# A change to a kernel

A Trainium2 kernel in raw Bass. Each change is traced through the code before it is run; then its result is given, and at the end why.

## The kernel

This version passes the check below. Parts that the changes do not touch are left out, as marked.

~~~python
import concourse.bass as bass
from concourse import mybir
from contextlib import ExitStack
COPIES = "CCCCDABDABDABDABCDABCDABCDABCD"
LIST_PARTS = ((0, 16, 0, 5, 3, 4), (0, 16, 1, 16, 4, 4), (0, 16, 0, 18, 4, 3), (0, 8, 1, 0, 1, 4), (8, 8, 1, 4, 3, 4))
LAYER0_TILES = (0, 1, 2, 3, 4)
MATES = 104
def field_of(copy):
    return 8 * "ABCD".index(COPIES[copy // 8]) + copy % 8
def cin_tower_kernel(nc, dense_t, ids, table, first_row, w_top1, b_top1, w_top2, b_top2, w_top3,
                     w0_in, w0_swapped_in, w1_in, w2_in, y_out):
    fp32, i32 = mybir.dt.float32, mybir.dt.int32
    ALU, ACT = mybir.AluOpType, mybir.ActivationFunctionType
    P = 128
    _, PERIODS, GATHERS = ids.shape
    FIELDS = len(first_row)
    EMB = table.shape[1]
    HID = w1_in.shape[2]
    CTX, BATCH = dense_t.shape
    TOP1, TOP2 = w_top1.shape[1], w_top2.shape[1]
    BT = BATCH // PERIODS
    HALF = 512
    PART = HALF // 2
    N = 2 * HALF
    DH = EMB // 2
    QUAD = P // FIELDS
    EMBS = 2
    TILES = FIELDS // QUAD
    STEPS = 2 * TILES
    UNITS = 2
    QUADS = TILES // UNITS
    SUBS = 2 * PERIODS
# ... lines 33 to 58 stand in the diff
        return [(*stream, half, u) for half in range(2) for u in range(UNITS) for stream in (a, b)]
    MADE = [unit for j in range(SUBS) for unit in vector_units(j)]
    def made(layer, s, half, u):
        return MADE.index((layer, s, half, u)) + 1
    def pairs_of(j, half, u):
        return 2 * UNITS * j + UNITS * half + u + 1
# ... lines 65 to 86 stand in the diff
                (19, 1): (1, 0), (21, 1): (1, 1), (23, 1): (1, 2), (25, 1): (1, 3),
                (27, 1): (2, 0), (29, 0): (2, 1), (29, 2): (2, 2), (30, 0): (2, 3),
                (30, 1): (3, 0)}
    def top1_stages(g):
        return 2 if TOWER[g][1] == 4 else 1
    def stages(g):
# ... lines 93 to 102 stand in the diff
        if value > 0:
            eng.wait_ge(sem, value)
    with ExitStack() as ctx:
        def sb(name, shape, dt=fp32):
# ... lines 107 to 109 left out
        def sem(name):
            return ctx.enter_context(nc.semaphore(name))
# ... lines 112 to 121 left out
        ident = sb("ident", [P, P])
        idx = sb("idx", [P, PERIODS, GATHERS], i32)
        emb = [sb(f"emb{n}", [P, GATHERS * EMB]) for n in range(EMBS)]
        rows = sb("rows", [P, BUFFERS * TILES, N])
        mates = sb("mates", [P, N])
        prod0 = sb("prod0", [P, RING0, N])
        prod = sb("prod", [P, RING, QUADS, HALF])
        base = prod0[:, 0, 0:GATHERS].bitcast(i32)
        zin12 = [sb(f"zin12{n}", [P, N]) for n in range(2)]
        zin3 = sb("zin3", [P, N])
        za = sb("za", [P, BATCH])
        zb_field = sb("zb_field", [P, N])
        zb, field = zb_field[0:HID + CTX, :], zb_field[FIELD:FIELD + FIELDS, :]
        zc = [sb(f"zc{n}", [P, BT]) for n in range(2)]
        h1 = sb("h1", [P, TOP1 // P, 4 * BT])
# ... lines 137 to 142 stand in the diff
        acc = [ps(f"acc{n}", [P, HALF]) for n in "ab"]
# ... lines 144 to 149 stand in the diff
        s_top, s_ctx = sem("s_top"), sem("s_ctx")
# ... lines 151 to 160 stand in the diff
        s_x1 = [sem(f"s_x1{n}") for n in "ab"]
        s_x2 = [sem(f"s_x2{n}") for n in "ab"]
        s_z1, s_z2, s_z3 = sem("s_z1"), sem("s_z2"), sem("s_z3")
        s_eight, s_half12, s_half3 = sem("s_eight"), sem("s_half12"), sem("s_half3")
        s_za, s_zb, s_zc = sem("s_za"), sem("s_zb"), sem("s_zc")
        s_tower, s_act, s_y = sem("s_tower"), sem("s_act"), sem("s_y")
        s_wide, s_ones = sem("s_wide"), sem("s_ones")
        s_last1, s_last_h1, s_last2 = sem("s_last1"), sem("s_last_h1"), sem("s_last2")
        s_last3, s_last_row, s_last_y = sem("s_last3"), sem("s_last_row"), sem("s_last_y")
        def tower_cols(g):
            first, count = TOWER[g]
            return slice(first * BT, (first + count) * BT)
        def y_of(g):
            at = tower_cols(g).start % TOP1
            return yv[:, at:at + TOWER[g][1] * BT]
        def third(p):
            upper = p % 2 if p < LAST - 1 else LAST - p
            return slice(upper * HID, (upper + 1) * HID)
        def sums_alone(s):
            return acc0 if s % 2 else acc[1]
        def last_group(g):
            return g == len(TOWER) - 1
        def top1_sums(g, j):
# ... lines 184 to 195 stand in the diff
                    to = bass.AP(field_dram.tensor, (q % LISTS * LENGTH + first * 8) * N,
                                 [[HALF, 2 * count], [step * 8 * N, times], [1, HALF]])
# ... lines 198 to 204 stand in the diff
                part = bass.AP(field_dram.tensor, (q % LISTS * LENGTH + MATES) * N, [[N, P], [1, N]])
                sp.dma_start(mates[:, :], part).then_inc(s_mates, 16)
            def spread_rows(q, t, count, done):
                part = bass.AP(field_dram.tensor, (q % LISTS * LENGTH + t) * N, [[N, P], [1, count * N]])
                to = slot(q, t)
                sp.dma_start(rows[:, to:to + count, :], part).then_inc(done, 16)
            def rows_in(q, g):
                t, count = GROUPS[g]
                if q >= BUFFERS:
                    sp.wait_ge(s_prod, made(2, 2 * (q - BUFFERS) + 1, 1, g))
                wait_for(sp, s_rows[g], (q - 1) * 16)
                spread_rows(q, t, count, s_rows[g])
            def y_send(g):
                if last_group(g):
                    sp.wait_ge(s_last_y, 1)
                else:
                    sp.wait_ge(s_act, stages_before(g + 1))
                sp.dma_start(y_out[tower_cols(g), :].rearrange("b o -> o b"), y_of(g)).then_inc(s_y, 16)
            sp.dma_start(idx[:, :, :], ids).then_inc(s_idx, 16)
            sp.dma_start(w0[:, :, :], w0_in).then_inc(s_w0, 16)
            sp.dma_start(w0_swapped, w0_swapped_in).then_inc(s_w0, 16)
            for w, w_in in ((w1, w1_in), (w2, w2_in)):
                sp.dma_start(w[:, :, :], w_in).then_inc(s_w12, 16)
            sp.dma_start(t1a[:, :], w_top1[0:P, :]).then_inc(s_top, 16)
            sp.dma_start(t1b[:, :], w_top1[P:, :]).then_inc(s_top, 16)
            sp.dma_start(t2[:, :, :], w_top2.rearrange("(t p) n -> p t n", p=P)).then_inc(s_top, 16)
            sp.dma_start(t3[:, :], w_top3.rearrange("(t p) o -> p (t o)", p=P),
                         allow_slow_non_contiguous=True).then_inc(s_top, 16)
            sp.dma_start(b1[:, :], b_top1.rearrange("(t p) -> p t", p=P),
                         allow_slow_non_contiguous=True).then_inc(s_top, 16)
# ... lines 235 to 244 stand in the diff
                for g in range(len(GROUPS)):
                    rows_in(q, g)
# ... lines 247 to 253 stand in the diff
            sp.wait_ge(s_y, 32)
            for g in range(2, len(TOWER)):
                y_send(g)
            sp.wait_ge(s_y, len(TOWER) * 16)
        @block.gpsimd
        def _(pool):
            nc.gpsimd.memset(ident[:, :], 0.0).then_inc(s_ident0, 1)
            pool.wait_ge(s_ident0, 1)
            nc.gpsimd.affine_select(out=ident[:, :], in_=ident[:, :], compare_op=ALU.not_equal, fill=1.0,
                                    base=0, pattern=[[-1, P]], channel_multiplier=1).then_inc(s_ident, 1)
            def gather(q, first, count):
                if q >= PERIODS:
                    return
                if first == 0:
                    wait_for(pool, s_turned, q - EMBS + 1)
                for j in range(first, first + count):
# ... lines 270 to 286 stand in the diff
                                        ALU.mult).then_inc(s_prod0p, 1)
            def add_halves(z, n, done):
                by_d = z.rearrange("k (b d) -> k b d", d=EMB)
                nc.gpsimd.tensor_tensor(by_d[:, :, 0:DH], by_d[:, :, 0:DH], by_d[:, :, DH:EMB], ALU.add).then_inc(s_eight, 1)
                pool.wait_ge(s_eight, n)
                nc.gpsimd.tensor_tensor(by_d[:, :, 0:QUAD], by_d[:, :, 0:QUAD], by_d[:, :, QUAD:DH], ALU.add).then_inc(done, 1)
            def halve12(p):
                pool.wait_ge(s_z1, p + 1)
                pool.wait_ge(s_z2, 2 * p + 2)
                add_halves(zin12[p % 2][:, :], p + p // 2 + 1, s_half12)
            def halve3(p):
                pool.wait_ge(s_z3, 2 * p + 2)
                if p == LAST - 1:
                    pool.wait_ge(s_half12, PERIODS)
                    add_halves(zin3[third(p), :], PERIODS + p // 2 + 1, s_half3)
# ... lines 302 to 319 stand in the diff
                gather(q + 2, 0, STRETCH)
                for k in range(3, L0):
                    product0(q, k)
                gather(q + 2, STRETCH, STRETCH)
                halve12(q - 2)
                gather(q + 2, 2 * STRETCH, STRETCH)
                if q % 2 == 1:
# ... lines 327 to 333 stand in the diff
        @block.vector
        def _(dve):
            for f, row in enumerate(first_row):
                part = slice(f // GATHERS * BT, (f // GATHERS + 1) * BT)
                last = nc.vector.memset(base[part, f % GATHERS:f % GATHERS + 1], row)
            last.then_inc(s_base, 1)
            dve.wait_ge(s_base, 1)
            dve.wait_ge(s_idx, 16)
            base_row = base.rearrange("q (o j) -> q o j", o=1).to_broadcast([P, PERIODS, GATHERS])
# ... lines 343 to 368 stand in the diff
                if u == 0:
# ... lines 370 to 379 stand in the diff
            def sum12(p):
                dve.wait_ge(s_half12, p + 1)
                sum_d(za[:, p * BT:(p + 1) * BT], zin12[p % 2], QUAD, s_za)
            def sum3(p):
                if p < LAST:
                    dve.wait_ge(s_half3, (p + 1) // 2 if p < LAST - 1 else PERIODS // 2)
                if p < LAST - 1:
                    wait_for(dve, s_zb, p - 3)
                    sum_d(zc[p // 2 % 2], zin3, QUAD, s_zc)
                elif p == LAST - 1:
                    wait_for(dve, s_zb, p - 2)
                    sum_d(zc[p // 2 % 2][third(p), :], zin3[third(p), :], QUAD, s_zc)
                else:
                    dve.wait_ge(s_z3, 2 * p + 2)
                    sum_d(zb[0:HID, p * BT:(p + 1) * BT], zin3[third(p), :], EMB, s_zb)
# ... lines 395 to 402 stand in the diff
                        if i == 5 and j == SUBS - 1:
# ... lines 404 to 412 stand in the diff
            nc.vector.scalar_tensor_tensor(w3_row, top2_last[:, 0:TOP2], 0.0, w3_row, ALU.max, ALU.mult,
                                           accum_out=y_last).then_inc(s_last3, 1)
# ... lines 415 to 423 stand in the diff
                    mm = nc.tensor.matmul(spread[part, d // QUAD * P:(d // QUAD + 1) * P], by_d[:, d, :], ident[:, :],
                                          start=True, stop=True)
                mm.then_inc(s_turned, 1)
            def contract(to, w, operand, first, last):
                for c in range(2):
                    mm = nc.tensor.matmul(to[c * HID:(c + 1) * HID, :], w, operand[:, c * HALF:(c + 1) * HALF],
                                          start=first, stop=last)
                return mm
            def keep_busy(to, times):
                for _ in range(times):
# ... lines 434 to 440 stand in the diff
                if k == 0:
                    wait_for(pe, s_x1[1], 2 * q)
                    wait_for(pe, s_z1, q)
# ... lines 444 to 454 stand in the diff
                                              prod[:, (made(layer, s, half, u) - 1) % RING, i, :],
                                              start=(step == 0), stop=(step == STEPS - 1))
                mm.then_inc(s_used, 1)
            def outer_alone(s, half, u):
                n = made(2, s, half, u) - 1
                pe.wait_ge(s_prod, n + 1)
                if (half, u) == (0, 0):
                    if s % 2 == 0:
                        pe.wait_ge(s_x2[1], SUBS - 1)
                    else:
                        pe.wait_ge(s_z1, PERIODS)
                for i in range(QUADS):
                    step = half * TILES + QUADS * u + i
                    for c in range(2):
                        mm = nc.tensor.matmul(sums_alone(s)[c * HID:(c + 1) * HID, 0:PART],
                                              w2[:, step, :], prod[:, n % RING, i, c * PART:(c + 1) * PART],
                                              start=(step == 0), stop=(step == STEPS - 1))
                mm.then_inc(s_used, 1)
            def tower_step(g, stage, fields):
                first, count = TOWER[g]
                width = count * BT
# ... lines 476 to 482 stand in the diff
                    pe.wait_ge(s_zb, first + count)
                    for j in range(parts):
                        nc.tensor.matmul(top1_sums(g, j), t1a[:, m[j]], za[:, cols], start=True, stop=False)
                        mm = nc.tensor.matmul(top1_sums(g, j), t1b[:, m[j]], zb[:, cols], start=False, stop=True)
                elif stage == top1_stages(g):
                    for j in range(TOP2 // P):
                        for k in range(TOP1 // P):
                            mm = nc.tensor.matmul(tower[:, j * width:(j + 1) * width], t2[:, k, j * P:(j + 1) * P],
                                                  h1[:, k, 0:width], start=(k == 0), stop=(k == TOP1 // P - 1))
                else:
                    for k in range(TOP2 // P):
                        mm = nc.tensor.matmul(tower[0:1, 0:width], t3[:, k:k + 1], h2[:, k, 0:width],
                                              start=(k == 0), stop=(k == TOP2 // P - 1))
                mm.then_inc(s_tower, 1)
            def last_tower(g, fields):
                first, count = TOWER[g]
                cols = tower_cols(g)
                m = [slice(j * P, (j + 1) * P) for j in range(TOP1 // P)]
                pe.wait_ge(s_za, first + count)
                pe.wait_ge(s_z2, SUBS)
                pe.wait_ge(s_z3, SUBS - 2)
# ... lines 504 to 506 left out
                pe.wait_ge(s_zb, first + count)
# ... lines 508 to 510 left out
                pe.wait_ge(s_z3, SUBS - 1)
                pe.wait_ge(s_wide, 32)
                pe.wait_ge(s_ones, 1)
                nc.tensor.matmul(top2_last[:, 0:TOP2], ones, b2_row, start=True, stop=False)
                for k in range(TOP1 // P):
                    pe.wait_ge(s_last_h1, k + 1)
                    mm = nc.tensor.matmul(top2_last[:, 0:TOP2], h1[:, k, 0:count * BT], t2[:, k, :], start=False,
                                          stop=(k == TOP1 // P - 1))
                mm.then_inc(s_last2, 1)
# ... lines 520 to 559 stand in the diff
        @block.scalar
# ... lines 561 to 567 stand in the diff
                    last = nc.scalar.activation(by_d[:, d, :, :, :], turned[d * FIELDS:(d + 1) * FIELDS, :, :, :], ACT.Copy)
                last.then_inc(s_field, 1)
            def relu_twice(to, src, done):
                for h in range(2):
                    last = nc.scalar.activation(to[h * HID:(h + 1) * HID, :], src, ACT.Relu)
                last.then_inc(done, 1)
            def relu_changed_over(to, src, done):
                for block in range(P // FIELDS):
                    of = (block + 1) % 2 * FIELDS
                    last = nc.scalar.activation(to[block * FIELDS:(block + 1) * FIELDS, :], src[of:of + FIELDS, :],
                                                ACT.Relu)
                last.then_inc(done, 1)
            def relu_by_d(to, src, c, count):
                by_d = to.rearrange("k (b d) -> k d b", d=EMB)
                return nc.scalar.activation(by_d[:, c * count:(c + 1) * count, :], src.rearrange("k (d b) -> k d b", b=BT),
                                            ACT.Relu)
            def layer0_of(s):
                return acc0[s % 2 * HID:(s % 2 + 1) * HID, :]
            def stream_of(layer, s):
                j = slot_of(layer, s)
                side = streams(j).index((layer, s))
# ... lines 589 to 595 stand in the diff
                else:
# ... lines 597 to 604 stand in the diff
                    relu_changed_over(x_of(2, s)[1], stream_of(1, s), s_x2[1])
            def z1(q):
                if q >= 2:
                    act.wait_ge(s_za, q - 1)
                for c in range(2):
                    last = relu_by_d(zin12[q % 2][0:HID, :], layer0_of(2 * q + c), c, DH)
                last.then_inc(s_z1, 1)
            def z2(s):
                act.wait_ge(s_used, taken(1, s, 1, UNITS - 1))
                relu_by_d(zin12[s // 2 % 2][HID:P, :], stream_of(1, s), s % 2, DH).then_inc(s_z2, 1)
            def z3(s):
                act.wait_ge(s_used, taken(2, s, 1, UNITS - 1))
                wait_for(act, s_zc, s // 4)
                if slot_of(2, s) < SUBS - 1:
                    last = relu_by_d(zin3[third(s // 2), :], stream_of(2, s), s % 2, DH)
                else:
                    for c in range(2):
                        last = relu_by_d(zin3[third(s // 2), :], sums_alone(s)[c * HID:(c + 1) * HID, 0:PART], s % 2 * 2 + c, DH // 2)
                last.then_inc(s_z3, 1)
            def zb_out(periods):
                act.wait_ge(s_zc, periods[-1] // 2 + 1)
                for p in periods:
                    nc.scalar.activation(zb[0:HID, p * BT:(p + 1) * BT], zc[p // 2 % 2][third(p), :],
                                         ACT.Copy).then_inc(s_zb, 1)
            def tower_step(g, stage):
# ... lines 630 to 639 left out
                elif stage == top1_stages(g):
                    for j in range(TOP2 // P):
                        done = nc.scalar.activation(h2[:, j, 0:width], tower[:, j * width:(j + 1) * width], ACT.Relu,
                                                    bias=b2[:, j:j + 1])
# ... lines 644 to 681 stand in the diff
                    input1(j + 2, 0)
                for i in range(4 * UNITS):
                    if (j, i) in TOWER_AT:
                        tower_step(*TOWER_AT[j, i])
            z3(SUBS - 2)
            zb_out([LAST - 1])
# ... lines 688 to 695 left out
            nc.scalar.activation(y_of(len(TOWER) - 1), y_row, ACT.Copy).then_inc(s_last_y, 1)
def kernel(**inputs):
# ... lines 698 to 703 left out
    fields = np.asarray(given["ids"]).shape[1]
# ... lines 705 to 736 left out
~~~

## The check

Each version is built for the chip and then run in the instruction-level simulator with its race detector on. The run must end, and the outputs must be finite and agree with the reference within bounds. A version can fail by a data race, a semaphore race, a deadlock, NaN or inf, wrong values, a read of memory that it has not written, or a refusal by the build. The simulator fills memory that was never written with NaN and refuses most reads of bytes that still belong to an earlier tile.

## Change 1, to the kernel above

~~~diff
--- before.py
+++ after.py
@@ -33,26 +33,29 @@
     L0 = len(LAYER0_TILES)
     RING0 = 5
     GROUPS = [(0, 4), (4, 4)]
-    FIRST = [(0, 2), (2, 2), (4, 1), (5, 3)]
+    PICKED = [MATES, 0, 1, 2, 3, 4, 5, 6, 7]
     BUFFERS = 3
     LISTS = 3
     RING = 5
     YV, FIELD = 96, 96
     LENGTH = 8 * len(COPIES)
     LAST = PERIODS - 1
+    EARLY = [[(1, 0), (1, 1)], [(2, 0), (2, 1)], [(1, 2), (1, 3)], [(2, 2), (2, 3)], [(1, 4), (1, 5)]]
     def streams(j):
-        if j == 0:
-            return [(1, 0), (1, 1)]
+        if j < len(EARLY):
+            return EARLY[j]
         if j == SUBS - 1:
             return [(2, j - 1), (2, j)]
         return [(1, j + 1), (2, j - 1)]
     def slot_of(layer, s):
-        return max(s - 1, 0) if layer == 1 else min(s + 1, SUBS - 1)
+        return next(j for j in range(SUBS) if (layer, s) in streams(j))
+    def feeds(j):
+        return j in (0, 2, 4)
     def vector_units(j):
         a, b = streams(j)
-        if 1 <= j < SUBS - 1:
+        if len(EARLY) < j < SUBS - 1:
             a, b = b, a
-        if j == 1:
+        if j in (1, 3, 5):
             return [(*stream, half, u) for half in range(2) for stream in (a, b) for u in range(UNITS)]
         if j == SUBS - 1:
             return [(*stream, half, u) for stream in (a, b) for half in range(2) for u in range(UNITS)]
@@ -65,22 +68,15 @@
     def taken(layer, s, half, u):
         j = slot_of(layer, s)
         return pairs_of(j, half, u) if j < SUBS - 1 else made(layer, s, half, u) - pairs_of(j, 0, 0) + 1
-    FIELDS_AT = {(0, 3): 2}
-    SUM0 = {}
+    FIELDS_AT = {(0, 0): 1, (0, 3): 2}
+    SUM0 = {(1, 1): [(k, 1) for k in range(L0)], (2, 3): [(k, 2) for k in range(L0)]}
     for q in range(3, PERIODS):
         FIELDS_AT[2 * q - 5, 3] = q
-    for q in range(2, PERIODS):
+    for q in range(3, PERIODS):
         SUM0[2 * q - 2, 0] = [(k, q) for k in range(3)]
         SUM0[2 * q - 2, 1] = [(k, q) for k in range(3, L0)]
     STRETCH = GATHERS // 4
-    def stretches(q):
-        if q < 2:
-            return [(0, GATHERS, 0)]
-        if q == 2:
-            return [(0, 9, 0), (9, 4, pairs_of(0, 0, 0)), (13, 3, pairs_of(0, 0, 1))]
-        if q == 3:
-            return [(0, 5, pairs_of(0, 1, 0)), (5, 5, pairs_of(0, 1, 1))]
-        return [(0, 5, 0), (5, 5, pairs_of(2, 1, 0)), (10, 6, pairs_of(3, 0, 0))]
+    SOON = 10
     Y_FIRST = 13
     TOWER = [(0, 4), (4, 4), (8, 4), (12, 2), (14, 2)]
     TOWER_AT = {(11, 1): (0, 0), (13, 1): (0, 1), (15, 1): (0, 2), (17, 1): (0, 3),
@@ -93,10 +89,10 @@
         return top1_stages(g) + 2
     def stages_before(g):
         return sum(stages(a) for a in range(g))
-    def on_vector(q):
-        return q < 2
+    def on_vector(q, k):
+        return q < 2 or q == 2 and k < 2
     def made_before(q, k, vector):
-        return sum(on_vector(a) == vector for a in range(q + 1) for b in range(L0) if (a, b) < (q, k))
+        return sum(on_vector(a, b) == vector for a in range(q + 1) for b in range(L0) if (a, b) < (q, k))
     def slot(q, t):
         return q % BUFFERS * TILES + t
     def wait_for(eng, sem, value):
@@ -137,6 +133,8 @@
         h2 = sb("h2", [P, TOP2 // P, 4 * BT])
         w3_row, b2_row = mates[:, 0:TOP2], mates[0:1, TOP2:2 * TOP2]
         ones, y_last = mates[0:1, HALF:HALF + P], mates[:, HALF + P:HALF + P + 1]
+        pick = h2[:, :, :].rearrange("p m b -> p (m b)")[:, 0:LENGTH]
+        field0 = zin12[1][:, 0:HALF]
         w0_swapped = h1[:, :, :].rearrange("p m b -> p (m b)")[:, 0:L0 * HID].rearrange("p (t k) -> p t k", k=HID)
         x1 = [ps(f"x1{n}", [P, HALF]) for n in "ab"]
         x2 = [ps(f"x2{n}", [P, HALF]) for n in "ab"]
@@ -144,6 +142,7 @@
         acc0 = ps("acc0", [P, HALF])
         spread = ps("spread", [P, HALF])
         tower = spread
+        picked_at = [x1, x2, acc, x1, x2, acc, acc, (x1[1], x2[1]), acc]
         top2_last, y_row = acc[1], x1[1][0:1, 0:P]
         field_dram = nc.dram_tensor("field_dram", [LISTS, LENGTH, N], fp32, kind="Internal").ap()
         s_w0, s_w0sum, s_w12 = sem("s_w0"), sem("s_w0sum"), sem("s_w12")
@@ -151,10 +150,12 @@
         s_idx, s_base, s_at = sem("s_idx"), sem("s_base"), sem("s_at")
         s_ident0, s_ident = sem("s_ident0"), sem("s_ident")
         s_gather = [sem(f"s_gather{n}") for n in range(EMBS)]
+        s_gather_late = sem("s_gather_late")
         s_turned, s_field, s_listed = sem("s_turned"), sem("s_field"), sem("s_listed")
         s_mates = sem("s_mates")
         s_rows = [sem(f"s_rows{g}") for g in range(len(GROUPS))]
-        s_first = [sem(f"s_first{t}") for t in range(len(FIRST))]
+        s_pick, s_picked, s_copied = sem("s_pick"), sem("s_picked"), sem("s_copied")
+        s_field0, s_field0v, s_matesv, s_part = sem("s_field0"), sem("s_field0v"), sem("s_matesv"), sem("s_part")
         s_prod0v, s_prod0p = sem("s_prod0v"), sem("s_prod0p")
         s_prod, s_used = sem("s_prod"), sem("s_used")
         s_l0 = sem("s_l0")
@@ -184,12 +185,21 @@
             width = TOWER[g][1] * BT
             return (x1[0], acc[0], *x2)[j][:, 0:width] if last_group(g) else tower[:, j * width:(j + 1) * width]
         def x_of(layer, s):
-            return x2 if (layer, s) == (1, 1) else x1 if layer == 1 or s == SUBS - 1 else x2
+            j = slot_of(layer, s)
+            if j < len(EARLY):
+                return x2 if s % 2 else x1
+            return x1 if layer == 1 or s == SUBS - 1 else x2
+        def ahead(layer, s):
+            return next(a for a in streams(slot_of(layer, s) - 1) if x_of(*a) is x_of(layer, s))
+        def turned_at(f, d):
+            return spread[d * FIELDS:(d + 1) * FIELDS, 0:2 * P].rearrange("q (g f b) -> q f g b", f=2, b=BT)[:, f, :, :]
+        def field0_at(f, d):
+            return field0[f * FIELDS:(f + 1) * FIELDS, :].rearrange("n (g d b) -> n d g b", d=QUAD, b=BT)[:, d, :, :]
         block = ctx.enter_context(nc.Block())
         @block.sync
         def _(sp):
             def list_fields(q):
-                sp.wait_ge(s_field, q + 1)
+                sp.wait_ge(s_field, q)
                 if q >= LISTS:
                     sp.wait_ge(s_prod, made(1, 2 * (q - LISTS), 0, UNITS - 1))
                 for j, count, half, first, step, times in LIST_PARTS:
@@ -198,7 +208,7 @@
                     part = bass.AP(zb_field[:, :].tensor, (FIELD + 2 * j) * N + half * HALF,
                                    [[N, 2 * count], [0, times], [1, HALF]])
                     sp.dma_start(to, part).then_inc(s_listed, 16)
-                sp.wait_ge(s_listed, (q + 1) * len(LIST_PARTS) * 16)
+                sp.wait_ge(s_listed, q * len(LIST_PARTS) * 16)
             def mates_in(q):
                 wait_for(sp, s_prod0v, made_before(q, 0, True))
                 wait_for(sp, s_prod0p, made_before(q, 0, False))
@@ -235,10 +245,6 @@
             sp.dma_start(b2[:, :], b_top2.rearrange("(t p) -> p t", p=P),
                          allow_slow_non_contiguous=True).then_inc(s_top, 16)
             sp.dma_start(zb[HID:HID + CTX, :], dense_t).then_inc(s_ctx, 16)
-            list_fields(0)
-            mates_in(0)
-            for g, (t, count) in enumerate(FIRST):
-                spread_rows(0, t, count, s_first[g])
             for q in range(1, PERIODS):
                 list_fields(q)
                 mates_in(q)
@@ -247,7 +253,7 @@
                 if q == Y_FIRST:
                     y_send(0)
                     sp.wait_ge(s_y, 16)
-            sp.wait_ge(s_prod0p, (PERIODS - 2) * L0)
+            sp.wait_ge(s_prod0p, made_before(LAST, L0, False))
             sp.dma_start(w3_row, bass.AP(w_top3.tensor, w_top3.offset, [[0, P], [1, TOP2]])).then_inc(s_wide, 16)
             sp.dma_start(b2_row, b_top2.rearrange("(o n) -> o n", o=1)).then_inc(s_wide, 16)
             y_send(1)
@@ -270,17 +276,14 @@
                     pool.indirect_dma_start(
                         out=emb[q % EMBS][:, j * EMB:(j + 1) * EMB], out_offset=None, in_=table,
                         in_offset=bass.IndirectOffsetOnAxis(ap=idx[:, q, j:j + 1], axis=0)
-                    ).then_inc(s_gather[q % EMBS], 16)
-            def gather_early(q):
-                for first, count, pairs in stretches(q):
-                    wait_for(pool, s_used, pairs)
-                    gather(q, first, count)
+                    ).then_inc(s_gather_late if q == 0 and j >= SOON else s_gather[q % EMBS], 16)
             def product0(q, k):
                 t = LAYER0_TILES[k]
-                if k == 0:
-                    pool.wait_ge(s_mates, (q + 1) * 16)
+                if k == 0 or on_vector(q, k - 1):
+                    pool.wait_ge(s_mates, q * 16)
+                    pool.wait_ge(s_rows[0], q * 16)
                 for g, (start, _) in enumerate(GROUPS):
-                    if t == start:
+                    if t == start and g > 0:
                         pool.wait_ge(s_rows[g], q * 16)
                 wait_for(pool, s_l0, q * L0 + k - RING0 + 1)
                 nc.gpsimd.tensor_tensor(prod0[:, (q * L0 + k) % RING0, :], rows[:, slot(q, t), :], mates[:, :],
@@ -302,18 +305,36 @@
                 else:
                     add_halves(zin3[:, :], p + p // 2 + 2, s_half3)
             pool.wait_ge(s_at, 1)
-            gather_early(0)
+            gather(0, 0, GATHERS)
+            gather(1, 0, 2)
             pool.wait_ge(s_turned, 1)
-            gather_early(1)
-            pool.wait_ge(s_l0, L0)
-            gather_early(2)
-            gather_early(3)
+            gather(1, 2, 4)
+            pool.wait_ge(s_picked, 4)
+            gather(1, 6, 5)
+            pool.wait_ge(s_l0, 3)
+            gather(1, 11, 5)
+            gather(2, 0, 5)
+            pool.wait_ge(s_used, pairs_of(0, 0, 0))
+            gather(2, 5, 4)
+            pool.wait_ge(s_used, pairs_of(0, 0, 1))
+            gather(2, 9, 4)
+            pool.wait_ge(s_used, pairs_of(0, 1, 0))
+            gather(2, 13, 3)
+            gather(3, 0, STRETCH)
             halve12(0)
-            gather(3, 10, 2)
+            gather(3, STRETCH, STRETCH)
+            pool.wait_ge(s_used, pairs_of(1, 0, 0))
+            gather(3, 2 * STRETCH, STRETCH)
+            pool.wait_ge(s_used, pairs_of(1, 0, 1))
             gather(3, 3 * STRETCH, STRETCH)
-            for k in range(L0):
+            gather(4, 0, STRETCH)
+            for k in range(2, L0):
                 product0(2, k)
-            gather_early(4)
+            gather(4, STRETCH, STRETCH)
+            pool.wait_ge(s_used, pairs_of(2, 0, 0))
+            gather(4, 2 * STRETCH, STRETCH)
+            pool.wait_ge(s_used, pairs_of(2, 0, 1))
+            gather(4, 3 * STRETCH, STRETCH)
             for q in range(3, PERIODS):
                 for k in range(3):
                     product0(q, k)
@@ -327,7 +348,7 @@
                     halve3(q - 2)
                 gather(q + 2, 3 * STRETCH, STRETCH)
             halve12(LAST - 1)
-            pool.wait_ge(s_prod0p, (PERIODS - 2) * L0)
+            pool.wait_ge(s_prod0p, made_before(LAST, L0, False))
             nc.gpsimd.memset(ones, 1.0).then_inc(s_ones, 1)
             halve12(LAST)
             halve3(LAST - 1)
@@ -343,26 +364,47 @@
             nc.vector.tensor_tensor(idx[:, :, :], idx[:, :, :], base_row, ALU.add).then_inc(s_at, 1)
             dve.wait_ge(s_w0, 32)
             nc.vector.tensor_tensor(w0[:, :, :], w0[:, :, :], w0_swapped, ALU.add).then_inc(s_w0sum, 1)
+            dve.wait_ge(s_ident, 1)
+            for c in range(2):
+                for j, count, half, first, step, times in LIST_PARTS:
+                    part = c * HID * P + c * HID + half * FIELDS + 2 * j + c
+                    ones_of = bass.AP(ident[:, :].tensor, part, [[P, HID], [0, times], [2, count]])
+                    to = bass.AP(h2[:, :, :].tensor, c * HID * TOP2 * 2 + 8 * first, [[TOP2 * 2, HID], [8 * step, times], [1, count]])
+                    last = nc.vector.tensor_scalar_max(to, ones_of, 0.0)
+            last.then_inc(s_pick, 1)
+            dve.wait_ge(s_turned, 1)
+            for d in (2, 3):
+                for f in range(2):
+                    last = nc.vector.tensor_copy(field0_at(f, d), turned_at(f, d))
+            last.then_inc(s_field0v, 1)
+            dve.wait_ge(s_field0v, 1)
+            dve.wait_ge(s_field0, 1)
+            nc.vector.tensor_copy(field0[HID:P, :], field0[0:HID, :]).then_inc(s_field0v, 1)
+            dve.wait_ge(s_picked, 1)
+            nc.vector.tensor_copy(mates[:, HALF:N], picked_at[0][1][:, :]).then_inc(s_matesv, 1)
             def rows_wait(q, t):
                 if q == 0:
-                    for g, (start, _) in enumerate(FIRST):
-                        if t == start:
-                            dve.wait_ge(s_first[g], 16)
+                    dve.wait_ge(s_copied, PICKED.index(t) + 1)
                 else:
                     for g, (start, _) in enumerate(GROUPS):
                         if t == start:
                             dve.wait_ge(s_rows[g], q * 16)
             def product0(q, k):
                 t = LAYER0_TILES[k]
-                if k == 0:
-                    dve.wait_ge(s_mates, (q + 1) * 16)
+                if (q, k) == (0, 0):
+                    dve.wait_ge(s_matesv, 1)
+                elif k == 0:
+                    dve.wait_ge(s_mates, q * 16)
                 rows_wait(q, t)
                 wait_for(dve, s_l0, q * L0 + k - RING0 + 1)
                 nc.vector.tensor_tensor(prod0[:, (q * L0 + k) % RING0, :], rows[:, slot(q, t), :], mates[:, :],
                                         ALU.mult).then_inc(s_prod0v, 1)
-            def outer(layer, s, half, u):
+            def outer(layer, s, half, u, part=None):
                 n = made(layer, s, half, u) - 1
                 q, c = s // 2, s % 2
+                if part == 1:
+                    outer_tiles(n, layer, s, half, u, QUADS // 2, QUADS // 2).then_inc(s_prod, 1)
+                    return
                 if (layer, half, c) == (1, 0, 0):
                     for t in range(QUADS * u, QUADS * (u + 1)):
                         rows_wait(q, t)
@@ -370,10 +412,15 @@
                     dve.wait_ge((s_x1 if layer == 1 else s_x2)[half], s + 1)
                 if n >= RING:
                     dve.wait_ge(s_used, taken(*MADE[n - RING]))
-                at = slot(q, QUADS * u)
-                xs = x_of(layer, s)[half][:, :].rearrange("q (o n) -> q o n", o=1).to_broadcast([P, QUADS, HALF])
-                nc.vector.tensor_tensor(prod[:, n % RING, :, :], rows[:, at:at + QUADS, c * HALF:(c + 1) * HALF], xs,
-                                        ALU.mult).then_inc(s_prod, 1)
+                if part == 0:
+                    outer_tiles(n, layer, s, half, u, 0, QUADS // 2).then_inc(s_part, 1)
+                else:
+                    outer_tiles(n, layer, s, half, u, 0, QUADS).then_inc(s_prod, 1)
+            def outer_tiles(n, layer, s, half, u, first, count):
+                c, at = s % 2, slot(s // 2, QUADS * u + first)
+                xs = x_of(layer, s)[half][:, :].rearrange("q (o n) -> q o n", o=1).to_broadcast([P, count, HALF])
+                return nc.vector.tensor_tensor(prod[:, n % RING, first:first + count, :],
+                                               rows[:, at:at + count, c * HALF:(c + 1) * HALF], xs, ALU.mult)
             def sum_d(to, z, count, done):
                 nc.vector.tensor_reduce(to[:, :], z[:, :].rearrange("k (b d) -> k b d", d=EMB)[:, :, 0:count],
                                         mybir.AxisListType.X, ALU.add).then_inc(done, 1)
@@ -395,8 +442,14 @@
             for k in range(L0):
                 product0(0, k)
             for j in range(SUBS):
-                for i, unit in enumerate(vector_units(j)):
-                    outer(*unit)
+                units = vector_units(j)
+                for i, unit in enumerate(units):
+                    if feeds(j) and i == len(units) - 2:
+                        for part in range(2):
+                            for last_unit in units[-2:]:
+                                outer(*last_unit, part)
+                    elif not feeds(j) or i < len(units) - 2:
+                        outer(*unit)
                     if j % 2 == 1:
                         if i == 2 and j > 1:
                             sum12(j // 2 - 1)
@@ -404,9 +457,12 @@
                             sum12(LAST)
                         if i == 6 and j > 1 and (j % 4 == 1 or j == SUBS - 1):
                             sum3(j // 2 - 1)
-                if j == 0:
-                    for k in range(L0):
-                        product0(1, k)
+                    if (j, i) == (1, 5):
+                        for k in range(L0):
+                            product0(1, k)
+                if j == 2:
+                    for k in range(2):
+                        product0(2, k)
             sum3(LAST)
             dve.wait_ge(s_wide, 32)
             dve.wait_ge(s_last2, 1)
@@ -415,9 +471,14 @@
         @block.tensor
         def _(pe):
             def turn_fields(q, towers):
-                wait_for(pe, s_field, q)
+                if q == 1:
+                    pe.wait_ge(s_field0, 1)
+                wait_for(pe, s_field, q - 1)
                 wait_for(pe, s_act, towers)
-                pe.wait_ge(s_gather[q % EMBS], (q // EMBS + 1) * GATHERS * 16)
+                if q == 0:
+                    pe.wait_ge(s_gather_late, (GATHERS - SOON) * 16)
+                else:
+                    pe.wait_ge(s_gather[q % EMBS], ((q // EMBS + 1) * GATHERS - (q + 1) % EMBS * (GATHERS - SOON)) * 16)
                 by_d = emb[q % EMBS][:, :].rearrange("b (n d) -> b d n", d=DH)
                 for d in range(DH):
                     part = slice(d % QUAD * FIELDS, (d % QUAD + 1) * FIELDS)
@@ -434,7 +495,7 @@
                     nc.tensor.matmul(to, w1[:, 0:2, :].rearrange("p s k -> p (s k)"),
                                      w2[:, 0:TILES, :].rearrange("p s k -> p (s k)"), start=True, stop=True)
             def layer0(k, q):
-                if on_vector(q):
+                if on_vector(q, k):
                     pe.wait_ge(s_prod0v, made_before(q, k, True) + 1)
                 else:
                     pe.wait_ge(s_prod0p, made_before(q, k, False) + 1)
@@ -444,11 +505,25 @@
                 contract(acc0, w0[:, k, :], prod0[:, (q * L0 + k) % RING0, :], k == 0, k == L0 - 1).then_inc(s_l0, 1)
             def outer(j, half, u):
                 units = [(*stream, half, u) for stream in streams(j)]
-                pe.wait_ge(s_prod, max(made(*unit) for unit in units))
-                if (half, u) == (0, 0) and j >= 2:
-                    pe.wait_ge(s_x2[1], j)
+                in_parts = feeds(j) and (half, u) == (1, UNITS - 1)
+                if in_parts:
+                    pe.wait_ge(s_part, j + 2)
+                else:
+                    pe.wait_ge(s_prod, max(made(*unit) for unit in units))
+                if (half, u) == (0, 0):
+                    if j == 0:
+                        pe.wait_ge(s_copied, len(PICKED))
+                    elif j in (2, 4):
+                        pe.wait_ge(s_x2[1], j)
+                        pe.wait_ge(s_z2, j)
+                    elif j in (3, 5):
+                        pe.wait_ge(s_z3, j - 1)
+                    elif j > 5:
+                        pe.wait_ge(s_x2[1], j)
                 for i in range(QUADS):
                     step = half * TILES + QUADS * u + i
+                    if in_parts and i == QUADS // 2:
+                        pe.wait_ge(s_prod, max(made(*unit) for unit in units))
                     for side, (layer, s, _, _) in enumerate(units):
                         mm = nc.tensor.matmul(acc[j % 2][side * HID:(side + 1) * HID, :],
                                               (w1 if layer == 1 else w2)[:, step, :],
@@ -476,7 +551,7 @@
                 cols = tower_cols(g)
                 parts = TOP1 // P // top1_stages(g)
                 wait_for(pe, s_act, stages_before(g) + stage)
-                pe.wait_ge(s_field, fields)
+                pe.wait_ge(s_field, fields - 1)
                 if stage < top1_stages(g):
                     m = [slice((parts * stage + j) * P, (parts * stage + j + 1) * P) for j in range(parts)]
                     pe.wait_ge(s_za, first + count)
@@ -520,40 +595,51 @@
                 tower_step(g - 1, 2, fields)
                 pe.wait_ge(s_last3, 1)
                 nc.tensor.matmul(y_row, y_last, ident[:, :], start=True, stop=True).then_inc(s_last_row, 1)
+            def pick_tile(n):
+                first = PICKED[n]
+                for c in range(2):
+                    part = slice(c * HID, (c + 1) * HID)
+                    mm = nc.tensor.matmul(picked_at[n][c][:, :], pick[part, first:first + P], field0[part, :], start=True,
+                                          stop=True)
+                mm.then_inc(s_picked, 1)
             pe.wait_ge(s_ident, 1)
+            pe.wait_ge(s_w12, 32)
+            pe.wait_ge(s_gather[0], SOON * 16)
+            keep_busy(acc[1][:, :], 5)
             turn_fields(0, 0)
-            pe.wait_ge(s_w12, 32)
-            pe.wait_ge(s_listed, len(LIST_PARTS) * 16)
-            keep_busy(acc[1][:, :], 5)
+            pe.wait_ge(s_pick, 1)
+            pe.wait_ge(s_field0, 1)
+            pe.wait_ge(s_field0v, 2)
+            for n in range(1 + L0):
+                if n >= 3:
+                    pe.wait_ge(s_copied, n - 2)
+                    pe.wait_ge(s_matesv, 1)
+                pick_tile(n)
             pe.wait_ge(s_w0sum, 1)
             for k in range(L0):
                 layer0(k, 0)
-            turn_fields(1, 0)
-            keep_busy(acc[1][:, :], 5)
+            for n in range(1 + L0, len(PICKED)):
+                pe.wait_ge(s_copied, n - 1 if n == len(PICKED) - 1 else 1 + L0)
+                pick_tile(n)
+            keep_busy(spread[:, :], 3)
             pe.wait_ge(s_top, 6 * 16)
             pe.wait_ge(s_ctx, 16)
-            towers, turned = 0, 2
+            towers, turned = 0, 1
             for j in range(SUBS):
                 for i in range(2 * UNITS if j < SUBS - 1 else 4 * UNITS):
                     if j < SUBS - 1:
                         outer(j, i // UNITS, i % UNITS)
                     else:
                         outer_alone(*vector_units(j)[i][1:])
-                    if (j, i) == (0, 2 * UNITS - 1):
-                        for k in range(L0):
-                            layer0(k, 1)
                     if (j, i) in TOWER_AT:
                         g, stage = TOWER_AT[j, i]
                         tower_step(g, stage, turned)
                         towers += 1
+                    if (j, i) == (0, 2 * UNITS - 1):
+                        keep_busy(acc[1][:, :], 5)
                     if (j, i) in FIELDS_AT:
                         turn_fields(FIELDS_AT[j, i], towers)
                         turned += 1
-                    if (j, i) == (0, 2 * UNITS - 1):
-                        keep_busy(acc[1][:, :], 5)
-                    if (j, i) == (1, UNITS - 1):
-                        pe.wait_ge(s_field, turned)
-                        keep_busy(spread[:, :], 3)
                     for k, q in SUM0.get((j, i), []):
                         layer0(k, q)
             last_tower(len(TOWER) - 1, turned)
@@ -561,7 +647,7 @@
         def _(act):
             def fields_out(q):
                 act.wait_ge(s_turned, q + 1)
-                wait_for(act, s_listed, q * len(LIST_PARTS) * 16)
+                wait_for(act, s_listed, (q - 1) * len(LIST_PARTS) * 16)
                 by_d = field[:, :].rearrange("n (f g d b) -> n d g f b", f=2, g=DH // QUAD, b=BT)
                 turned = spread[:, 0:2 * P].rearrange("q (g f b) -> q g f b", f=2, b=BT)
                 for d in range(QUAD):
@@ -589,7 +675,7 @@
                 return acc[j % 2][side * HID:(side + 1) * HID, :]
             def input1(s, half):
                 if s >= 2:
-                    act.wait_ge(s_prod, made(1, 0 if s == 2 else s - 1, half, UNITS - 1))
+                    act.wait_ge(s_prod, made(*ahead(1, s), half, UNITS - 1))
                 if half == 0:
                     act.wait_ge(s_l0, (s // 2 + 1) * L0)
                     relu_twice(x_of(1, s)[0], layer0_of(s), s_x1[0])
@@ -597,8 +683,7 @@
                     relu_changed_over(x_of(1, s)[1], layer0_of(s), s_x1[1])
             def input2(s, half):
                 act.wait_ge(s_used, taken(1, s, 1, UNITS - 1))
-                last = (1, 1) if s == 0 else (1, s) if s == SUBS - 1 else (2, s - 1)
-                act.wait_ge(s_prod, made(*last, half, UNITS - 1))
+                act.wait_ge(s_prod, made(*ahead(2, s), half, UNITS - 1))
                 if half == 0:
                     relu_twice(x_of(2, s)[0], stream_of(1, s), s_x2[0])
                 else:
@@ -644,38 +729,80 @@
                 else:
                     done = nc.scalar.activation(y_of(g), tower[0:1, 0:width], ACT.Copy)
                 done.then_inc(s_act, 1)
-            fields_out(0)
+            def rows_out(n):
+                act.wait_ge(s_picked, n + 1)
+                if n == 0:
+                    last = nc.scalar.activation(mates[:, 0:HALF], picked_at[0][0][:, :], ACT.Copy)
+                else:
+                    for c in range(2):
+                        last = nc.scalar.activation(rows[:, slot(0, PICKED[n]), c * HALF:(c + 1) * HALF],
+                                                    picked_at[n][c][:, :], ACT.Copy)
+                last.then_inc(s_copied, 1)
+            act.wait_ge(s_turned, 1)
+            for d in (0, 1):
+                for f in range(2):
+                    last = nc.scalar.activation(field0_at(f, d), turned_at(f, d), ACT.Copy)
+            last.then_inc(s_field0, 1)
+            for n in range(1 + L0):
+                rows_out(n)
+            act.wait_ge(s_copied, 1 + L0)
             input1(0, 0)
             input1(1, 0)
-            fields_out(1)
+            for n in range(1 + L0, len(PICKED)):
+                rows_out(n)
+            act.wait_ge(s_copied, len(PICKED) - 1)
             input1(0, 1)
             input1(1, 1)
+            fields_out(1)
             z1(0)
             act.wait_ge(s_top, 6 * 16)
-            input2(0, 0)
-            input2(0, 1)
-            input1(2, 0)
-            fields_out(2)
-            input1(2, 1)
-            z1(1)
+            for s in range(2):
+                input2(s, 0)
+            for s in range(2):
+                input2(s, 1)
             z2(0)
             z2(1)
-            for j in range(1, SUBS):
-                if j >= 2:
-                    input2(j - 1, 1)
-                    if j < SUBS - 1:
-                        input1(j + 1, 1)
-                    if j == SUBS - 1:
-                        input2(j, 0)
-                        input2(j, 1)
-                    z2(j)
+            fields_out(2)
+            for half in range(2):
+                input1(2, half)
+                input1(3, half)
+            z1(1)
+            z3(0)
+            z3(1)
+            fields_out(3)
+            for half in range(2):
+                input2(2, half)
+                input2(3, half)
+            z2(2)
+            z2(3)
+            for half in range(2):
+                input1(4, half)
+                input1(5, half)
+            z1(2)
+            z3(2)
+            z3(3)
+            fields_out(4)
+            input1(6, 0)
+            for j in range(5, SUBS):
+                if j == 5:
+                    input2(4, 0)
+                input2(j - 1, 1)
+                if j < SUBS - 1:
+                    input1(j + 1, 1)
+                if j == SUBS - 1:
+                    input2(j, 0)
+                    input2(j, 1)
+                if j == 5:
+                    z2(4)
+                z2(j)
+                if j > 5:
                     z3(j - 2)
-                    if j % 4 == 2 and j > 2:
-                        zb_out([j // 2 - 3, j // 2 - 2])
-                    if (j - 1, 3) in FIELDS_AT:
-                        fields_out(FIELDS_AT[j - 1, 3])
-                    if j % 2 == 1 and j < SUBS - 1:
-                        z1(j // 2 + 1)
+                if j % 4 == 2:
+                    zb_out([j // 2 - 3, j // 2 - 2])
+                if (j - 1, 3) in FIELDS_AT and j > 5:
+                    fields_out(FIELDS_AT[j - 1, 3])
+                if j % 2 == 1 and j < SUBS - 1:
+                    z1(j // 2 + 1)
                 if j < SUBS - 1:
                     input2(j, 0)
                 if j < SUBS - 2:
~~~

### Trace

**Step 1, inventory.**
- Constants: FIRST goes; PICKED and EARLY arrive. `streams`, `slot_of`, `vector_units` give slots 0 to 4 two streams of one layer.
- FIELDS_AT, SUM0, `on_vector(q, k)`: fields 1 turn at (0,0); layer 0 of periods 1 and 2 moves to (1,1) and (2,3).
- Buffers: `pick` in h2, `field0` in zin12[1], `picked_at` over x1, x2, acc.
- Semaphores: s_gather_late, s_pick, s_picked, s_copied, s_field0, s_field0v, s_matesv, s_part; s_first goes.
- SP: period 0 is no longer listed; s_field and s_listed counts drop by one period.
- Pool: new gather schedule, products (2, 2..4).
- Vector: pick matrix, half of field0, half of mates, split units.
- PE: picks, new acc waits. Scalar: rows_out and a new prologue.

**Step 2, sizes.** The code gives P=128, HID=64, N=1024, TILES=8, SUBS=32 for 16 periods, consistent with FIELDS=32, EMB=16, BT=64, GATHERS=16. LENGTH is 240. h2's row is 2·256=512 words, equal to the AP's `TOP2 * 2` if TOP2=256, which the w3_row/b2_row/ones layout fits. No tensor is added.

**Step 3, is pick fully and correctly written?** LIST_PARTS cover copies 5,6,8,9,11,12,14,15; 16,17,20,21,24,25,28,29; 18,19,22,23,26,27; 0..3; 4,7,10,13: all 30, each once. The source `ident[c*64+k, c*64+half*32+2j+c+2i]` is one exactly at k=half*32+2(j+i)+c. In field0, row f*32+2j+dhalf holds field 16f+j, embedding half dhalf, in (g d b) order. So pick c gives the c half of the list row. The largest column read is 104+127=231, below 240. Values agree with the former DRAM route, whose tile t had row t+p in partition p.

**Step 4, field0.** Scalar copies d=0,1 (spread quadrants 0,1), Vector d=2,3 (quadrants 2,3). They share a bank but no bank × quadrant, which the Trainium skill's PSUM page says may run together. Columns written differ. `field0[HID:P] <- field0[0:HID]` follows `s_field0v >= 1` and `s_field0 >= 1`; PE waits for s_field0v 2. Overwriting comes from z1(1), after Scalar has seen s_picked 9.

**Step 5, do picks reuse banks too early?** n=0,1,2 are first uses. n=3 (x1) waits s_copied 1 and s_matesv 1, covering both readers of x1. n=4 waits 2, n=5 waits 3. n=6 (acc) waits 6, meaning copy 5. n=7 uses x1[1], x2[1], whose copies 3 and 4 lie within 6. n=8 (acc) waits `n - 1`=7, copy 6. Meanwhile input1(0,0) and input1(1,0) write x1[0] and x2[0], untouched by pick 7. input1(0,1) follows `s_copied >= 8`. outer(0) waits 9. Row tiles 0 and 64 of one pick go to different banks; pick 7's swapped row tile meets x1[1] long drained. Closed.

**Step 6, gather counts.** Period 0: 10 increments on s_gather[0], 6 on the late one. q=2 waits (32-6)·16=416; q=4 waits 42·16; q=1 waits 256. gather(2,0) waits s_turned 1, gather(3,0) 2, gather(4,0) 3. No later DMA can fill an earlier wait.

**Step 7, could the start deadlock?** Pool's `s_picked >= 4` needs copies 0 and mates, not gather(1). gather(1,11,5) needs s_l0 3, available before PE's turn_fields(1) at (0,0). gather(2) ends after s_used 3, before the turn at (0,3). gather(3) ends after s_used 6, before (1,3); halve12(0) between needs z2(1), which needs only s_used 4. gather(4) ends after 10, before (3,3). Pool products (2,2..4) need s_l0 8..10, from (1,1).

**Step 8, slot 1 on Vector and PE.** Order within a half: (2,0) u0,u1, (2,1) u0,u1. At i=5, n=13 waits MADE[8], pair 5; PE's outer(1,0,0) needs only n=10. Then products (1,k) need list 1, from fields_out(1), issued before input2. PE's layer0(0,1) needs s_x1[1] 2 and s_z1 1, both earlier in Scalar's order. Nothing circular.

**Step 9, split units.** j=0,2,4: part 0 of a, b, then part 1 of a, b. s_part reaches 2,4,6, matching `j + 2`. Part 1 raises s_prod in MADE order. PE tiles i=0,1 follow s_part, i=2,3 follow s_prod. Ring waits stand in part 0; part 1 follows on the FIFO queue.

**Step 10, x banks.** ahead: (2,0)->(1,0), (1,2)->(2,0), (1,3)->(2,1), (2,2)->(1,2), (1,6)->(1,4), (2,4)->(1,5), (2,31)->(1,31). Each names the last reader of that bank pair, by half and u=1.

**Step 11, acc banks.** j=2 waits s_x2[1] 2 and s_z2 2; j=3 s_z3 2; j=4 s_x2[1] 4, s_z2 4; j=5 s_z3 4. At j=6 only `s_x2[1] >= 6` is present: is z2(5) covered? Scalar issues z2(4), z2(5) before input2(5,0), input2(5,1); the Trainium skill calls ScalarE strict FIFO, so the sixth increment follows them. j=7: z2(6), z3(4) precede input2(6,1). acc0 in layer0(0,2) is closed by s_x1[1] 4 and s_z1 2.

**Step 12, rows, mates, list.** mates_in(2) waits s_prod0v 10; mates_in(3) waits 12 and s_prod0p 3. Pool's k=2 product waits s_mates 32 and rows[0] 32; tile 4 waits rows[1]. rows_in(3) waits made(2,1,1,g), after all (2,0) units and (2,1) for that group. list_fields(4) reuses buffer 1 after made(1,2,0,1), which waited both row groups of period 1. The final products total 80-12=68, as `made_before(LAST, L0, False)` gives.

**Step 13, spread and fields.** turn(1) follows s_field0 and s_field0v 2; turn(2) waits s_field 1. Fields_out(4) needs 240 on s_listed, which list 3 supplies. The tower wait `fields - 1` equals the last fields_out index, since `turned` counts period 0.

**Step 14, sums.** s_eight: halve12(0)=1, halve12(1)=2, halve3(1)=3, as computed. sum3(1) at (5,6) needs z3(3), already in the prologue; z3(4) waits s_zc 1. z1(2) waits s_za 1, from (3,2).

**Step 15, weighing.** No fault is found. The riskiest new access is pick 7 and 8 reusing x1[1], x2[1] and acc beside Scalar's inputs, closed by `pe.wait_ge(s_copied, n - 1 if ...)` and `act.wait_ge(s_copied, len(PICKED) - 1)`. Some helper lines are left out, so a little doubt stays. The expected result is a pass.

Verdict before the run: it passes the check (chance of passing: 84 in 100).

### Result

The version passed the check. It also gave the right result on a Trainium2 chip.

## Why change 1 passed

A near version failed with a data race:

~~~text
RaceCondition: Single-core race (core 0)
WRITE(x1b) without proper synchronization with prior op READ(x1b) which is Activation instruction #22, but this WRITE is only synchronized with Activation instructions through #21.
Prior Instruction I-4134 : ACT Activation wait:S[s_picked]>=8 out=[dt.float32@rows_set+6144:[[24576, 128], [1, 512]]] in=[dt.float32@x1b_set:[[512, 128], [1, 512]], 0, 1, 0] func=ActivationFunctionType.Copy 
Current Instruction I-4139 : ACT Activation out=[dt.float32@x1b_set:[[512, 32], [1, 512]]] in=[dt.float32@acc0_set+16384:[[512, 32], [1, 512]], 0, 1, 0] func=ActivationFunctionType.Relu 
  F
~~~

From that version to this one:

~~~diff
--- before.py
+++ after.py
@@ -746,8 +746,10 @@
             for n in range(1 + L0):
                 rows_out(n)
+            act.wait_ge(s_copied, 1 + L0)
             input1(0, 0)
             input1(1, 0)
             for n in range(1 + L0, len(PICKED)):
                 rows_out(n)
+            act.wait_ge(s_copied, len(PICKED) - 1)
             input1(0, 1)
             input1(1, 1)
~~~

The place that could most easily break is Scalar's own reuse of a PSUM bank. `picked_at[7]` is `(x1[1], x2[1])`. `rows_out(7)` reads `x1[1]` in its c=0 copy, which carries no increment; the c=1 copy raises `s_copied` to 8. `input1(0, 1)` then overwrites `x1[1]` from acc0. For s = 0 and half = 1, `input1` itself waits on nothing, and the `s_l0` wait in `input1(0, 0)` stands before those copies.

In the near version no wait between them covered that read of `x1[1]`. The message names the pair: I-4134, waiting for `s_picked` 8, reads x1b into rows at 6144 = 6·1024 (tile 6, `PICKED[7]`), and I-4139 writes x1b from acc0 at 16384 = 32·512, the first block of `relu_changed_over`. The write was ordered only through Activation #21; the read is #22.

`act.wait_ge(s_copied, len(PICKED) - 1)` waits for 8, so both reads of `rows_out(7)` are complete. `act.wait_ge(s_copied, 1 + L0)` waits for 6, covering `rows_out(3)` and `rows_out(4)`, the copies from `x1` and `x2`, before `input1(0, 0)` and `input1(1, 0)`. That order already stood: `s_l0` reaches 5 only after the vector engine's product of tile 4, which waits for `s_copied` 6. The message concerns only the other wait.

The rule comes from the message: the checker does not take Scalar's queue order as completion of an earlier read. The Trainium skill's VectorE page measures only same-engine read-after-write as stale, not this write after a read. The near version on a chip: not run.

The trace in hindsight. The forecast was right. Step 5 decided it: "`input1(0,1)` follows `s_copied >= 8`", with step 15 quoting the wait itself. The recounts hold: 416 on `s_gather[0]`, s_part 2, 4, 6, 68 Pool products, 240 on `s_listed`.

Step 5 is thin at one point. It clears `input1(0,0)` and `input1(1,0)` only against pick 7, and does not say what orders them after Scalar's copies from `x1[0]` and `x2[0]`: the `s_l0` wait, through the vector engine's `s_copied` waits, and again `act.wait_ge(s_copied, 1 + L0)`.

Step 2 inferred its sizes from unprinted shapes. The pass settles the remaining doubt about left-out helpers for these inputs.

To carry over. When a change makes an engine read PSUM banks in a prologue and the same engine soon overwrites them, check that a wait that covers the copies' completion, direct or through another engine that waited on it, or an explicit drain, stands before each overwrite, and that it includes the last reader of that bank.
